# A change to a kernel

A Trainium2 kernel in Tile for eight cores. Each change is traced through the code before it is run; then its result is given, and at the end why.

## The inputs

From the reference program:

~~~python
kernel_name = 'mk_xattn_ffn_d1_seqx_r4_626ebd'
~~~

The reference program's inputs, by name, type and shape, before any split over the cores:

~~~text
x: bfloat16 [2, 512, 512]
ctx_512: bfloat16 [2, 1024, 128]
L0_xattn_Wq: bfloat16 [2048, 512]
L0_xattn_w_kc_q: bfloat16 [16, 128, 384]
L0_xattn_w_kc_kv: bfloat16 [16, 128, 128]
L0_xattn_W_qr: bfloat16 [16, 384, 64]
L0_xattn_W_kr: bfloat16 [16, 128, 64]
L0_xattn_Wo: bfloat16 [512, 2048]
L0_ffn_gate_w: bfloat16 [2048, 512]
L0_ffn_gate_b: bfloat16 [2048]
L0_ffn_val_w: bfloat16 [2048, 512]
L0_ffn_val_b: bfloat16 [2048]
L0_ffn_out_w: bfloat16 [512, 2048]
L0_ffn_out_b: bfloat16 [512]
~~~

## The kernel

This version passes the check below.

~~~python
import ml_dtypes
import numpy as np
import concourse.bass as bass
import concourse.tile as tile
from concourse import mybir
from concourse.libnrt import PhysicalAddress, logical_to_physical_core_id
from concourse.kernels.custom_comms.operand import get_peer_info
BF = mybir.dt.bfloat16
F8 = mybir.dt.float8e4
F32 = mybir.dt.float32
OP = mybir.AluOpType
AF = mybir.ActivationFunctionType
AX = mybir.AxisListType
ET = mybir.EngineType
HS = ("core_b", "hbm")
ALL = ("core_a", "core_b", "hbm")
ZLO = 1e-20
ZHI = 1e30
GE = (ET.PE, ET.DVE, ET.Activation, ET.Pool, ET.SP)
MAGIC = 12582912.0
GROUP = [list(range(8))]
def input_shard_spec():
    return {
        "x": ("core_a", None, None),
        "ctx_512": ("core_a", None, None),
        "L0_xattn_Wq": (HS, None),
        "L0_xattn_w_kc_q": (HS, None, None),
        "L0_xattn_w_kc_kv": (HS, None, None),
        "L0_xattn_W_qr": (HS, None, None),
        "L0_xattn_W_kr": (HS, None, None),
        "L0_xattn_Wo": (None, HS),
        "L0_ffn_gate_w": (ALL, None),
        "L0_ffn_val_w": (ALL, None),
        "L0_ffn_out_w": (None, ALL),
    }
def _q_tables():
    inv = (1.0 / 10000.0 ** (np.arange(0, 384, 2, dtype=np.float32) / np.float32(384))).astype(np.float32)
    f = np.arange(512, dtype=np.float32)[:, None] * inv[None, :]
    sin = np.repeat(np.sin(f), 2, axis=-1).T
    cos = np.repeat(np.cos(f), 2, axis=-1).T
    sp = np.concatenate([sin[192:], -sin[:192]], axis=0)
    t = np.stack([cos.reshape(3, 128, 512), sp.reshape(3, 128, 512)])
    return np.ascontiguousarray(t.transpose(2, 1, 0, 3)).astype(ml_dtypes.bfloat16)
def _kv_tables():
    inv = (1.0 / 10000.0 ** (np.arange(0, 128, 2, dtype=np.float32) / np.float32(128))).astype(np.float32)
    f = np.arange(1024, dtype=np.float32)[:, None] * inv[None, :]
    sin = np.repeat(np.sin(f), 2, axis=-1)
    cos = np.repeat(np.cos(f), 2, axis=-1)
    sg = np.concatenate([-sin[:, :64], sin[:, 64:]], axis=1)
    t = np.stack([cos, sg]).reshape(2, 128, 8, 128)
    return np.ascontiguousarray(t.transpose(1, 0, 2, 3)).astype(ml_dtypes.bfloat16)
def _route(arm, r):
    lg = arm.logical - arm.logical % 8 + r
    pa = PhysicalAddress.from_phys(logical_to_physical_core_id(lg, arm.node_id_4), node_id=arm.node_id_4)
    return get_peer_info(arm.pa, pa)
def _some_engines(mask, n, start):
    bits = [i for i in range(16) if mask >> i & 1]
    return sum(1 << bits[(start + k) % len(bits)] for k in range(n))
def kernel(tc: tile.TileContext, ins: dict, outs: list) -> None:
    nc = tc.nc
    V, A, T, G, SP = nc.vector, nc.scalar, nc.tensor, nc.gpsimd, nc.sync
    out = outs[0]
    qtab_d = nc.inline_tensor(_q_tables(), name="qtab")
    kvtab_d = nc.inline_tensor(_kv_tables(), name="kvtab")
    ident_d = nc.inline_tensor(np.eye(128).astype(ml_dtypes.bfloat16), name="identc")
    with (
        tc.tile_pool(name="w", bufs=1) as W,
        tc.tile_pool(name="work", bufs=2) as K,
        tc.tile_pool(name="ptp", bufs=4) as PTP,
        tc.tile_pool(name="ps_s", bufs=3, space=bass.MemoryType.PSUM) as PS,
        tc.tile_pool(name="ps_a", bufs=1, space=bass.MemoryType.PSUM) as PA,
        tc.tile_pool(name="ps_c", bufs=3, space=bass.MemoryType.PSUM) as PC,
        tc.manual_schedule(engines={ET.PE, ET.DVE, ET.Activation, ET.SP, ET.Pool}),
    ):
        xt = W.tile([128, 4, 512], BF, name="xt", tag="e6")
        xr = ins["x"][0, :, :].rearrange("(t p) d -> p t d", p=128)
        ident = W.tile([128, 128], BF, name="ident")
        wq = W.tile([128, 4, 512], BF, name="wq", tag="e7")
        wqs = ins["L0_xattn_Wq"][:, :].rearrange("(h p) d -> p h d", p=128)
        wqr = W.tile([128, 4, 3, 64], BF, name="wqr")
        wkr = W.tile([128, 4, 64], BF, name="wkr")
        wkcq = W.tile([128, 4, 384], BF, name="wkcq")
        wkcqs = ins["L0_xattn_w_kc_q"][:, :, :].rearrange("h k q -> k h q")
        ctx = W.tile([128, 8, 128], BF, name="ctx")
        kvtab = W.tile([128, 2, 8, 128], BF, name="kvtab_s", tag="e8")
        qtab = W.tile([128, 3, 2, 512], BF, name="qtab_s", tag="e1")
        SP.dma_start(out=xt[:, 0, :], in_=xr[:, 0, :])
        A.dma_start(out=xt[:, 1, :], in_=xr[:, 1, :])
        SP.dma_start(out=wq[:, 0, :], in_=wqs[:, 0, :])
        A.dma_start(out=ident[:], in_=ident_d[:])
        SP.dma_start(out=xt[:, 2, :], in_=xr[:, 2, :])
        A.dma_start(out=xt[:, 3, :], in_=xr[:, 3, :])
        SP.dma_start(out=ctx[:], in_=ins["ctx_512"][0, :, :].rearrange("(p b) d -> p b d", p=128))
        SP.dma_start(out=wqr[:], in_=ins["L0_xattn_W_qr"][:, :, :].rearrange("h (p c) r -> p h c r", c=3))
        SP.dma_start(out=wkr[:], in_=ins["L0_xattn_W_kr"][:, :, :].rearrange("h d r -> d h r"))
        SP.dma_start(out=kvtab[:], in_=kvtab_d[:])
        SP.dma_start(out=wkcq[:, 0, :], in_=wkcqs[:, 0, :])
        for c in range(3):
            SP.dma_start(out=qtab[:, c, :, :], in_=qtab_d[:, c, :, :])
        SP.dma_start(out=wq[:, 1:4, :], in_=wqs[:, 1:4, :])
        SP.dma_start(out=wkcq[:, 1:4, :], in_=wkcqs[:, 1:4, :])
        wgv = W.tile([128, 2, 2, 512], BF, name="wgv", tag="e2")
        for i, n in enumerate(("L0_ffn_gate_w", "L0_ffn_val_w")):
            SP.dma_start(out=wgv[:, i, :, :], in_=ins[n][:, :].rearrange("(j p) d -> p j d", p=128))
        wout = W.tile([128, 4, 256], BF, name="wout")
        SP.dma_start(out=wout[:], in_=ins["L0_ffn_out_w"][:, :].rearrange("(o p) h -> p o h", p=128))
        wkv = W.tile([128, 4, 128], BF, name="wkv")
        SP.dma_start(out=wkv[:], in_=ins["L0_xattn_w_kc_kv"][:, :, :].rearrange("h k d -> k h d"))
        wo = W.tile([128, 4, 512], BF, name="wo")
        SP.dma_start(out=wo[:], in_=ins["L0_xattn_Wo"][:, :].rearrange("(o p) h -> p o h", p=128))
        pid = SP.partition_id()
        grp = SP.snap(pid % 4)
        xown = W.tile([128, 512], BF, name="xown")
        SP.dma_start(out=xown[:], in_=ins["x"][0, bass.ds(grp * 128, 128), :])
        gbr = W.tile([2, 2048], BF, name="gbr")
        vb = W.tile([128, 2048], BF, name="vb")
        ob = W.tile([128, 512], BF, name="ob")
        SP.dma_start(out=ob[:], in_=ins["L0_ffn_out_b"][:].unsqueeze(0).partition_broadcast(128))
        SP.dma_start(out=gbr[:], in_=ins["L0_ffn_gate_b"][:].unsqueeze(0).partition_broadcast(2))
        SP.dma_start(out=vb[:], in_=ins["L0_ffn_val_b"][:].unsqueeze(0).partition_broadcast(128))
        negh = W.tile([128, 4], F32, name="negh")
        V.memset(negh[:], -0.5)
        onesf = W.tile([128, 128], F32, name="onesf")
        V.memset(onesf[:], 1.0)
        c128 = W.tile([128, 1], F32, name="c128")
        V.memset(c128[:], 128.0)
        wz = W.tile([128, 512], BF, name="wz")
        V.memset(wz[:], 0.0)
        kvr = W.tile([128, 8, 136], BF, name="kvr")
        G.memset(kvr[:, :, 128:129], 1.0)
        dum = W.tile([128, 1], F32, name="dum")
        A.activation(out=dum[:], in_=negh[:, 0:1], func=AF.Exp)
        def psc(dt=F32):
            return PC.tile([128, 512] if dt == F32 else [128, 1024], dt, tag="c", name="psc")
        def warm(n, m=512, pool=None):
            if pool is None:
                wp = PA.tile([128, 512], F32, tag="av", name="wp")
            else:
                wp = PS.tile([128, 512], F32, tag="sc", name="wp")
            for _ in range(n):
                T.matmul(wp[:, 0:m], lhsT=wz[:, 0:128], rhs=wz[:, 0:m], start=True, stop=True)
        def a4(ap, a=4):
            return ap.rearrange("p (a b) -> p a b", a=a)
        def ecopy(eng, dst, srct):
            if eng is A:
                A.copy(out=dst, in_=srct)
            else:
                V.tensor_copy(out=dst, in_=srct)
        wqc = W.tile([128, 4, 512], BF, name="wqc", tag="e5")
        wqm = W.tile([128, 4], F32, name="wqm")
        wqT = W.tile([128, 4, 512], BF, name="wqT")
        wqrT = W.tile([128, 2, 448], BF, name="wqrT")
        wkrT = W.tile([128, 2, 128], BF, name="wkrT")
        wfold = W.tile([128, 4, 6, 128], BF, name="wfold")
        woT = W.tile([128, 4, 512], BF, name="woT")
        vo = W.tile([128, 4, 512], BF, name="vo")
        starts = [0, 128, 256, 192, 320, 64]
        def wq_tr(h, eng=None):
            pt = psc(BF)
            for d in range(4):
                T.transpose(pt[:, d * 128 : (d + 1) * 128], wqc[:, h, d * 128 : (d + 1) * 128], ident[:])
            if eng is V:
                V.tensor_copy(out=wqT[:, :, h * 128 : (h + 1) * 128], in_=a4(pt[:, 0:512]))
            else:
                A.copy(out=wqT[:, :, h * 128 : (h + 1) * 128], in_=a4(pt[:, 0:512]))
        def rope_tr(p, eng):
            pt = psc(BF)
            for c in range(3):
                for j in range(2):
                    T.transpose(
                        pt[64 * j : 64 * j + 64, c * 128 : (c + 1) * 128], wqr[:, 2 * p + j, c, :], ident[:]
                    )
            T.transpose(
                pt[:, 384:512], wkr[:, 2 * p : 2 * p + 2, :].rearrange("p h r -> p (h r)"), ident[:]
            )
            ecopy(eng, wqrT[:, p, 0:384].rearrange("p (a c) -> p c a", c=3), a4(pt[:, 0:384], 3))
            ecopy(eng, wkrT[:, p, :], pt[:, 384:512])
            ecopy(eng, wqrT[:, p, 384:448], wqrT[:, p, 0:64])
        def fold(h, eng):
            lo = 64 * (h % 2)
            for part in range(2):
                pf = psc()
                for c in range(3):
                    s0 = starts[part * 3 + c]
                    T.matmul(
                        pf[:, c * 128 : (c + 1) * 128],
                        lhsT=wqrT[lo : lo + 64, h // 2, s0 : s0 + 128],
                        rhs=wkrT[lo : lo + 64, h // 2, :], start=True, stop=True,
                    )
                dst = wfold[:, h, part * 3 : part * 3 + 3, :]
                if eng is A:
                    A.copy(out=dst, in_=a4(pf[:, 0:384], 3))
                else:
                    V.tensor_copy(out=dst, in_=a4(pf[:, 0:384], 3))
        def vo_tr(h, eng):
            pt = psc(BF)
            for o in range(4):
                T.transpose(pt[:, o * 128 : (o + 1) * 128], wo[:, o, h * 128 : (h + 1) * 128], ident[:])
            ecopy(eng, woT[:, h, :], pt[:, 0:512])
        def vo_mm(h, eng):
            pf = psc()
            T.matmul(pf[:], lhsT=wkv[:, h, :], rhs=woT[:, h, :], start=True, stop=True)
            ecopy(eng, vo[:, h, :], pf[:])
        lnT = W.tile([128, 4, 512], BF, name="lnT", tag="f1")
        qpT = W.tile([128, 4, 512], BF, name="qpT")
        st_q = {}
        def qhk(h):
            pq = psc()
            for d in range(4):
                T.matmul(
                    pq[:], lhsT=wqT[:, d, h * 128 : (h + 1) * 128], rhs=lnT[:, d, :], start=d == 0, stop=d == 3
                )
            qT = K.tile([128, 512], BF, name="qT")
            A.copy(out=qT[:], in_=pq[:])
            st_q["qT"] = qT
            st_q["u"] = K.tile([128, 3, 2, 512], BF, name="u")
        def qbig(h, c):
            pb = psc()
            T.matmul(pb[:], lhsT=wkcq[:, h, c * 128 : (c + 1) * 128], rhs=st_q["qT"][:], start=True, stop=True)
            qb = K.tile([128, 512], BF, name="qb")
            A.copy(out=qb[:], in_=pb[:])
            for k in range(2):
                V.tensor_tensor(out=st_q["u"][:, c, k, :], in0=qb[:], in1=qtab[:, c, k, :], op=OP.mult)
        def qrot(h, cs):
            if 0 in cs:
                st_q["pq2"] = psc()
            pq2 = st_q["pq2"]
            for c in cs:
                for k in range(2):
                    T.matmul(
                        pq2[:], lhsT=wfold[:, h, k * 3 + c, :], rhs=st_q["u"][:, c, k, :],
                        start=k + c == 0, stop=k + c == 3,
                    )
            if 2 in cs:
                V.tensor_tensor(out=qpT[:, h, :], in0=pq2[:], in1=rbc[:], op=OP.mult)
        mv = W.tile([128, 4, 2], F32, name="mv")
        ve = W.tile([128, 4], F32, name="ve")
        rstd = W.tile([128, 4], F32, name="rstd")
        rbc = W.tile([128, 512], F32, name="rbc")
        identf = W.tile([128, 128], F32, name="identf")
        def ln_stats(t):
            st = K.tile([128, 6], F32, name="st")
            V.bn_stats(out=st[:], in_=xt[:, t, :])
            V.bn_aggr(out=mv[:, t, :], in_=st[:])
        def ln_rstd():
            V.tensor_scalar(out=ve[:], in0=mv[:, :, 1], scalar1=1e-5, scalar2=None, op0=OP.add)
            G.tensor_tensor(out=rstd[:], in0=ve[:], in1=negh[:], op=OP.pow)
        def ln_bcast():
            pr = psc()
            for t in range(4):
                T.matmul(
                    pr[:, t * 128 : (t + 1) * 128], lhsT=rstd[:, t : t + 1].broadcast_to([128, 128]), rhs=identf[:],
                    start=True, stop=True,
                )
            A.copy(out=rbc[:], in_=pr[:])
        def x_tr(t):
            pt = psc(BF)
            for d in range(4):
                T.transpose(pt[:, d * 128 : (d + 1) * 128], xt[:, t, d * 128 : (d + 1) * 128], ident[:])
            A.copy(out=lnT[:, :, t * 128 : (t + 1) * 128], in_=a4(pt[:, 0:512]))
        pq0 = PS.tile([128, 512], F32, tag="sc", name="pq0")
        def qhk0(t):
            for d in range(4):
                T.matmul(
                    pq0[:, t * 128 : (t + 1) * 128], lhsT=wqT[:, d, 0:128], rhs=lnT[:, d, t * 128 : (t + 1) * 128],
                    start=d == 0, stop=d == 3,
                )
        ln_stats(0)
        ln_stats(1)
        stw = K.tile([128, 6], F32, name="st")
        mvw = W.tile([128, 2], F32, name="mvw")
        V.bn_stats(out=stw[:], in_=wq[:, 0, :])
        V.bn_aggr(out=mvw[:], in_=stw[:])
        V.tensor_scalar(out=wqc[:, 0, :], in0=wq[:, 0, :], scalar1=mvw[:, 0:1], scalar2=None, op0=OP.subtract)
        V.tensor_copy(out=identf[:], in_=ident[:])
        ln_stats(2)
        ln_stats(3)
        ln_rstd()
        kt = W.tile([128, 8, 128], BF, name="kt")
        kc = W.tile([128, 8, 128], BF, name="kc")
        G.tensor_tensor(out=kt[:, :, 0:64], in0=ctx[:, :, 64:128], in1=kvtab[:, 1, :, 0:64], op=OP.mult)
        fall = [W.tile([128, 8, 256], BF, name="fall%d" % f) for f in range(2)]
        G.memset(fall[0][:], 0.0)
        warm(6)
        x_tr(0)
        x_tr(1)
        warm(1)
        x_tr(2)
        wq_tr(0)
        x_tr(3)
        warm(1)
        for t in range(4):
            qhk0(t)
        st_q["qT"] = K.tile([128, 512], BF, name="qT")
        st_q["u"] = K.tile([128, 3, 2, 512], BF, name="u")
        A.copy(out=st_q["qT"][:], in_=pq0[:])
        rope_tr(0, A)
        warm(1)
        V.tensor_tensor(out=kt[:, :, 64:128], in0=ctx[:, :, 0:64], in1=kvtab[:, 1, :, 64:128], op=OP.mult)
        V.tensor_tensor(out=kc[:], in0=ctx[:], in1=kvtab[:, 0, :, :], op=OP.mult)
        qbig(0, 0)
        V.tensor_tensor(out=kvr[:, :, 0:128], in0=kc[:], in1=kt[:], op=OP.add)
        kvrT = W.tile([128, 1024], BF, name="kvrT")
        qbig(0, 1)
        fold(0, A)
        qbig(0, 2)
        ln_bcast()
        pk = psc(BF)
        for b in range(8):
            T.transpose(pk[:, b * 128 : (b + 1) * 128], kvr[:, b, 0:128], ident[:])
        A.copy(out=kvrT[:, 0:512], in_=pk[:, 0:512])
        qrot(0, (0, 1, 2))
        A.copy(out=kvrT[:, 512:1024], in_=pk[:, 512:1024])
        rope_tr(1, A)
        def wq_center(h):
            junk = K.tile([128, 1024], BF, name="junk", tag="ka")
            A.activation(out=junk[:, 0:512], in_=wq[:, h, :], func=AF.Identity, accum_out=wqm[:, h : h + 1])
            eng = V if h == 1 else G
            eng.tensor_scalar(
                out=wqm[:, h : h + 1], in0=wqm[:, h : h + 1], scalar1=1.0 / 512, scalar2=None, op0=OP.mult
            )
            eng.tensor_scalar(
                out=wqc[:, h, :], in0=wq[:, h, :], scalar1=wqm[:, h : h + 1], scalar2=None, op0=OP.subtract
            )
        wq_center(1)
        G.memset(fall[1][:], 0.0)
        wsrc = (wgv[:, 0, :, :], wgv[:, 1, :, :], wout[:, :, :])
        asum = W.tile([128, 3], F32, name="asum")
        hp = W.tile([128, 3], F32, name="hp")
        hn = W.tile([128, 3], F32, name="hn")
        gsc = W.tile([128, 3], F32, name="gsc")
        wgvT = W.tile([128, 2, 4, 256], BF, name="wgvT")
        woutT = W.tile([128, 2, 512], BF, name="woutT")
        wgvA = [W.tile([128, 8, 4, 256], BF, name="wgvA%d" % i) for i in range(2)]
        woutA = W.tile([128, 8, 2, 512], BF, name="woutA")
        def gam_sum(i, eng):
            if eng is A:
                junk = K.tile([128, 1024], BF, name="junk", tag="ka")
                A.activation(
                    out=junk[:], in_=wsrc[i].rearrange("p a b -> p (a b)"), func=AF.Abs,
                    accum_out=asum[:, i : i + 1],
                )
                return
            V.tensor_reduce(
                out=asum[:, i : i + 1], in_=wsrc[i].rearrange("p a b -> p (a b)"), axis=AX.X, op=OP.add,
                apply_absolute_value=True,
            )
        gall = W.tile([16, 8, 3], F32, name="gall")
        def gam_send():
            pg = psc()
            T.matmul(pg[0:16, 0:3], lhsT=onesf[:, 0:16], rhs=asum[:], start=True, stop=True)
            gs = W.tile([16, 3], F32, name="gs")
            V.tensor_copy(out=gs[:], in_=pg[0:16, 0:3])
            with tc.collective(replica_groups=GROUP, shared_outs=[gall[:]], sems=1) as cc:
                inc = cc.remote_dma_broadcast_einops(
                    gall[:], gs[:], remote_sem=cc.sems[0], repeat="R p f -> S p R f"
                )
                cc.wait_inc(cc.sems[0], inc, acquire=[gall[:]])
        def gam_get():
            pg2 = psc()
            T.matmul(
                pg2[:, 0:24], lhsT=onesf[0:16, :], rhs=gall[:].rearrange("p a b -> p (a b)"), start=True, stop=True
            )
            gam = W.tile([128, 3], F32, name="gam")
            V.tensor_reduce(out=gam[:], in_=pg2[:, 0:24].rearrange("p (r f) -> p f r", f=3), axis=AX.X, op=OP.add)
            V.tensor_scalar(
                out=gam[:], in0=gam[:], scalar1=1.0 / (16 * 2048 * 512), scalar2=1e-5, op0=OP.mult, op1=OP.max
            )
            V.tensor_scalar(out=hp[:], in0=gam[:], scalar1=0.5, scalar2=None, op0=OP.mult)
            V.tensor_scalar(out=hn[:], in0=gam[:], scalar1=-0.5, scalar2=None, op0=OP.mult)
            V.tensor_scalar(out=gsc[:], in0=gam[:], scalar1=1.0 / 127.0, scalar2=None, op0=OP.mult)
        st_w = {}
        def tern_q(i):
            sf = wsrc[i].rearrange("p a b -> p (a b)")
            lo = K.tile([128, 1024], BF, name="tlo", tag="ka")
            hi = K.tile([128, 1024], BF, name="thi", tag="kc")
            qw = K.tile([128, 1024], BF, name="qw", tag="kb")
            V.tensor_scalar(out=lo[:], in0=sf, scalar1=hn[:, i : i + 1], scalar2=None, op0=OP.is_lt)
            V.tensor_scalar(out=hi[:], in0=sf, scalar1=hp[:, i : i + 1], scalar2=None, op0=OP.is_gt)
            V.tensor_tensor(out=qw[:], in0=hi[:], in1=lo[:], op=OP.subtract)
            st_w[i] = qw
        def tern_t(i):
            qw = st_w[i]
            pt = psc(BF)
            if i < 2:
                for d in range(4):
                    for j in range(2):
                        T.transpose(
                            pt[:, d * 256 + j * 128 : d * 256 + (j + 1) * 128],
                            qw[:, j * 512 + d * 128 : j * 512 + (d + 1) * 128], ident[:],
                        )
                V.tensor_copy(out=wgvT[:, i, :, :].rearrange("p a b -> p (a b)"), in_=pt[:])
            else:
                for j in range(2):
                    for o in range(4):
                        T.transpose(
                            pt[:, j * 512 + o * 128 : j * 512 + (o + 1) * 128],
                            qw[:, o * 256 + j * 128 : o * 256 + (j + 1) * 128], ident[:],
                        )
                V.tensor_copy(out=woutT[:].rearrange("p a b -> p (a b)"), in_=pt[:])
        def gather(dst, srct):
            with tc.collective(replica_groups=GROUP, shared_outs=[dst], sems=1) as cc:
                inc = cc.remote_dma_broadcast_einops(dst, srct, remote_sem=cc.sems[0], repeat="R p f -> S p R f")
                cc.wait_inc(cc.sems[0], inc, acquire=[dst])
        def gather_w(i):
            gather(
                wgvA[i][:].rearrange("p r b c -> p r (b c)"), wgvT[:, i, :, :].rearrange("p b c -> p (b c)")
            )
        def gather_o():
            gather(woutA[:].rearrange("p r a b -> p r (a b)"), woutT[:].rearrange("p a b -> p (a b)"))
        ctxA = W.tile([128, 4, 3, 128], BF, name="ctxA")
        ctxB = W.tile([128, 512], BF, name="ctxB")
        zA = W.tile([128, 3, 4], F32, name="zA")
        zB = W.tile([128, 4], F32, name="zB")
        st_a = {}
        def S(h, lb):
            sc = PS.tile([128, 512], F32, tag="sc", name="sc")
            T.matmul(sc[:], lhsT=kvrT[:, lb * 128 : (lb + 1) * 128], rhs=qpT[:, h, :], start=True, stop=True)
            pe = PTP.tile([128, 512], BF, name="pe")
            A.activation(out=pe[:], in_=sc[:], func=AF.Exp)
            st_a[lb] = pe
        def AV(h, lb):
            if lb == 0:
                st_a["av"] = PA.tile([128, 4, 256], F32, tag="av", name="av")
            av = st_a["av"]
            for sb in range(4):
                T.matmul(
                    av[:, sb, 0:129], lhsT=st_a[lb][:, sb * 128 : (sb + 1) * 128], rhs=kvr[:, lb, 0:129],
                    start=lb == 0 and sb % 2 == 0, stop=lb == 7 and sb % 2 == 1,
                )
        def norm(h):
            av = st_a["av"]
            rz = K.tile([128, 4], F32, name="rz")
            V.reciprocal(out=rz[:], in_=av[:, :, 128])
            cn = K.tile([128, 4, 128], BF, name="cn")
            for f in range(2) if h == 3 else [slice(0, 4)]:
                fs = slice(2 * f, 2 * f + 2) if h == 3 else f
                n = 2 if h == 3 else 4
                V.tensor_tensor(
                    out=cn[:, fs, :], in0=av[:, fs, 0:128],
                    in1=rz[:, fs].unsqueeze(2).broadcast_to([128, n, 128]), op=OP.mult,
                )
            V.tensor_copy(out=zA[:, h, :] if h < 3 else zB[:], in_=av[:, :, 128])
            st_a["cn"] = cn
        def cn_tr(h):
            pt = psc(BF)
            for sb in range(4):
                T.transpose(pt[:, sb * 128 : (sb + 1) * 128], st_a["cn"][:, sb, :], ident[:])
            V.tensor_copy(out=ctxA[:, :, h, :], in_=a4(pt[:, 0:512]))
        def run(fs):
            for f in fs:
                f[0](*f[1:])
        rcA = W.tile([128, 4, 3, 128], BF, name="rcA")
        rcB = W.tile([128, 4, 128], BF, name="rcB")
        voA = []
        st_c = {}
        def open_group():
            voA.extend(W.tile([128, 4, 512], BF, name="voA%d" % g, tag=t) for g, t in enumerate(("e6", "e7", "e5", "e8")))
            st_c["cm"] = tc.collective(
                replica_groups=GROUP, shared_outs=[rcA[:], rcB[:]] + [v[:] for v in voA], sems=3, stream="p"
            )
            st_c["cc"] = st_c["cm"].__enter__()
        def group_send(i, srcf, dstf):
            cc = st_c["cc"]
            for arm in tc.SwitchCoreId([ET.Pool], n=128):
                r = arm.logical % 8
                base = r - r % 4
                trs = []
                for j in range(4):
                    pi = _route(arm, base + j)
                    trs.append(
                        bass.RemoteDMATransfer(
                            dma_engine_mask=_some_engines(pi.peer_dma_mask, 4, 4 * j),
                            srcs=[srcf(j)],
                            dsts=[bass.Dst(dstf(r % 4), rid=pi.peer_routing_id, pnc=pi.peer_pid,
                                           write_sem=cc.sems[i].sem)],
                        )
                    )
                cc.remote_dma_fused(trs)
        def vo_send():
            open_group()
            group_send(
                0, lambda j: vo[:].rearrange("p a b -> p (a b)"), lambda g: voA[g][:].rearrange("p a b -> p (a b)")
            )
        zst = {}
        def guard(z, n, tag):
            c1 = W.tile([128, n], F32, name="zc1" + tag)
            c2 = W.tile([128, n], F32, name="zc2" + tag)
            zcn = W.tile([128, 1], F32, name="zcn" + tag)
            V.tensor_scalar(out=c1[:], in0=z, scalar1=ZLO, scalar2=None, op0=OP.is_ge)
            V.scalar_tensor_tensor(
                out=c2[:], in0=z, scalar=ZHI, in1=c1[:], op0=OP.is_le, op1=OP.mult, accum_out=zcn[:]
            )
            zst[tag] = zcn
        def flag(tag):
            pz = PC.tile([128, 512], F32, tag="c", name="pz")
            T.matmul(pz[0:1, 0:1], lhsT=zst[tag][:], rhs=onesf[:, 0:1], start=True, stop=True)
            zi = W.tile([1, 1], mybir.dt.int32, name="zi" + tag)
            V.tensor_copy(out=zi[:], in_=pz[0:1, 0:1])
            zst[tag] = zi
        def fallback(off, qs, dst):
            m2 = K.tile([128, 2], F32, name="m2")
            nm = K.tile([128, 1], F32, name="nm")
            for f in range(2):
                sc = PC.tile([128, 512], F32, tag="c", name="scf")
                T.matmul(sc[:], lhsT=qs, rhs=kvrT[:, 512 * f : 512 * f + 512], start=True, stop=True)
                V.tensor_reduce(out=m2[:, f : f + 1], in_=sc[:], axis=AX.X, op=OP.max)
            V.tensor_reduce(out=nm[:], in_=m2[:], axis=AX.X, op=OP.max)
            V.tensor_scalar(out=nm[:], in0=nm[:], scalar1=-1.0, scalar2=None, op0=OP.mult)
            pf = K.tile([128, 1024], BF, name="pf", tag="ka")
            for f in range(2):
                sc = PC.tile([128, 512], F32, tag="c", name="scf")
                T.matmul(sc[:], lhsT=qs, rhs=kvrT[:, 512 * f : 512 * f + 512], start=True, stop=True)
                A.activation(out=pf[:, 512 * f : 512 * f + 512], in_=sc[:], func=AF.Exp, bias=nm[:])
            pT = psc(BF)
            for lb in range(8):
                T.transpose(pT[:, lb * 128 : (lb + 1) * 128], pf[:, lb * 128 : (lb + 1) * 128], ident[:])
            pfT = K.tile([128, 1024], BF, name="pfT", tag="kb")
            V.tensor_copy(out=pfT[:], in_=pT[:])
            avf = psc()
            for lb in range(8):
                T.matmul(
                    avf[:, 0:129], lhsT=pfT[:, lb * 128 : (lb + 1) * 128], rhs=kvr[:, lb, 0:129],
                    start=lb == 0, stop=lb == 7,
                )
            rzf = K.tile([128, 1], F32, name="rzf")
            V.reciprocal(out=rzf[:], in_=avf[:, 128:129])
            cnf = K.tile([128, 128], BF, name="cnf")
            V.tensor_scalar(out=cnf[:], in0=avf[:, 0:128], scalar1=rzf[:], scalar2=None, op0=OP.mult)
            pc = psc(BF)
            T.transpose(pc[:, 0:128], cnf[:], ident[:])
            V.tensor_copy(out=dst, in_=pc[:, 0:128])
        def redo(tag, full, hs):
            good = nc.values_load(zst[tag][0:1, 0:1], engines=GE, min_val=0, max_val=full)
            with tc.If(good < full):
                with tc.For_i(0, 4, 1) as it:
                    off = it * 128
                    for h in hs:
                        if h == 3:
                            dst = ctxB[:, bass.ds(off, 128)]
                        else:
                            dst = ctxA[:].rearrange("p a b c -> p (a b c)")[:, bass.ds(it * 384 + h * 128, 128)]
                        fallback(off, qpT[:, h, bass.ds(off, 128)], dst)
        def guard_a():
            guard(zA[:].rearrange("p a b -> p (a b)"), 12, "a")
        def send_a():
            redo("a", 1536, (0, 1, 2))
            group_send(
                1, lambda j: ctxA[:, j, :, :].rearrange("p a b -> p (a b)"),
                lambda g: rcA[:, g, :, :].rearrange("p a b -> p (a b)"),
            )
        fills = {
            0: {2: [(wq_tr, 1, V), (wq_center, 2), (gam_sum, 0, V), (gam_sum, 1, V)],
                4: [(fold, 1, V), (gam_sum, 2, A)], 9: [(wq_tr, 2), (gam_send,), (vo_tr, 0, V)]},
            1: {2: [(fold, 2, V), (wq_center, 3)], 4: [(gam_get,), (tern_q, 0)], 8: [(tern_t, 0), (gather_w, 0)],
                9: [(wq_tr, 3), (vo_mm, 0, A)]},
            2: {2: [(fold, 3, V), (vo_tr, 1, V)], 3: [(vo_mm, 1, V)], 4: [(vo_tr, 2, A)], 5: [(vo_mm, 2, V)],
                8: [(vo_tr, 3, A)], 9: [(vo_mm, 3, V), (vo_send,)]},
            3: {2: [(tern_q, 1)], 4: [(tern_t, 1)], 3: [(tern_q, 2), (guard_a,)], 5: [(flag, "a")], 6: [(tern_t, 2)], 8: [(send_a,)]},
        }
        for h in range(4):
            def fill(k):
                run(fills[h].get(k, []))
            more = h < 3
            for lb in range(3):
                S(h, lb)
            if h > 0:
                cn_tr(h - 1)
            if 0 < h < 3:
                qhk(h + 1)
            fill(2)
            AV(h, 0)
            S(h, 3)
            fill(3)
            AV(h, 1)
            if h == 0:
                qhk(h + 1)
            S(h, 4)
            fill(4)
            if more:
                qbig(h + 1, 0)
            AV(h, 2)
            S(h, 5)
            fill(5)
            if more:
                qbig(h + 1, 1)
            AV(h, 3)
            S(h, 6)
            fill(6)
            if more:
                qbig(h + 1, 2)
            AV(h, 4)
            S(h, 7)
            if more:
                qrot(h + 1, (0, 1))
            AV(h, 5)
            if more:
                qrot(h + 1, (2,))
            fill(8)
            AV(h, 6)
            fill(9)
            AV(h, 7)
            norm(h)
        guard(zB[:], 4, "b")
        for f in range(2):
            warm(2 - f, pool=PS)
            pt = PS.tile([128, 1024], BF, tag="sc", name="pt3")
            for k in range(2):
                T.transpose(pt[:, k * 128 : (k + 1) * 128], st_a["cn"][:, 2 * f + k, :], ident[:])
            ecopy((A, V)[f], ctxB[:, 256 * f : 256 * f + 256], pt[:, 0:256])
        flag("b")
        redo("b", 512, (3,))
        group_send(2, lambda j: ctxB[:, j * 128 : (j + 1) * 128], lambda g: rcB[:, g, :])
        st_c["cc"].wait_inc(st_c["cc"].sems[0], 16, acquire=[v[:] for v in voA])
        st_c["cc"].wait_inc(st_c["cc"].sems[1], 16, acquire=[rcA[:]])
        st_c["cc"].wait_inc(st_c["cc"].sems[2], 16, acquire=[rcB[:]])
        st_c["cm"].__exit__(None, None, None)
        gather_w(1)
        gather_o()
        A.activation(out=dum[:], in_=negh[:, 0:1], func=AF.Silu)
        xs = psc()
        T.matmul(xs[:], lhsT=ident[:], rhs=xown[:], start=True, stop=False)
        for g in range(4):
            for h in range(3):
                T.matmul(xs[:], lhsT=rcA[:, g, h, :], rhs=voA[g][:, h, :], start=False, stop=False)
        for g in range(4):
            T.matmul(xs[:], lhsT=rcB[:, g, :], rhs=voA[g][:, 3, :], start=False, stop=g == 3)
        st2 = W.tile([128, 6], F32, name="st2")
        mv2 = W.tile([128, 2], F32, name="mv2")
        V.bn_stats(out=st2[:], in_=xs[:])
        V.bn_aggr(out=mv2[:], in_=st2[:])
        ve2 = W.tile([128, 1], F32, name="ve2")
        rs2 = W.tile([128, 1], F32, name="rs2")
        rl2 = W.tile([128, 1], F32, name="rl2")
        r127 = W.tile([128, 1], F32, name="r127")
        V.tensor_scalar(out=ve2[:], in0=mv2[:, 1:2], scalar1=1e-5, scalar2=None, op0=OP.add)
        G.tensor_tensor(out=rs2[:], in0=ve2[:], in1=negh[:, 0:1], op=OP.pow)
        G.tensor_scalar(out=rl2[:], in0=rs2[:], scalar1=127.0 * 1e5, scalar2=None, op0=OP.mult)
        xc = W.tile([128, 512], F32, name="xc", tag="e5")
        V.tensor_scalar(out=xc[:], in0=xs[:], scalar1=mv2[:, 0:1], scalar2=None, op0=OP.subtract)
        mx = W.tile([128, 1], F32, name="mx")
        V.tensor_reduce(out=mx[:], in_=xc[:], axis=AX.X, op=OP.max, apply_absolute_value=True)
        imx = W.tile([128, 1], F32, name="imx")
        V.reciprocal(out=imx[:], in_=mx[:])
        sx = W.tile([128, 1], F32, name="sx")
        V.tensor_scalar(out=sx[:], in0=imx[:], scalar1=127.0, scalar2=rl2[:], op0=OP.mult, op1=OP.min)
        warm(17)
        xq = W.tile([128, 512], BF, name="xq")
        xq1 = W.tile([128, 512], F32, name="xq1", tag="e4")
        xqT = W.tile([128, 4, 128], BF, name="xqT")
        xb = W.tile([128, 512], F32, name="xb", tag="e8")
        sls = [slice(0, 256), slice(256, 512)]
        for sl in sls:
            V.tensor_scalar(out=xq1[:, sl], in0=xc[:, sl], scalar1=sx[:], scalar2=127.0, op0=OP.mult, op1=OP.min)
        for sl in sls:
            V.tensor_scalar(out=xq1[:, sl], in0=xq1[:, sl], scalar1=-128.0, scalar2=MAGIC, op0=OP.max, op1=OP.add)
        for sl in sls:
            V.tensor_scalar(out=xq[:, sl], in0=xq1[:, sl], scalar1=MAGIC, scalar2=None, op0=OP.subtract)
        gx = W.tile([128, 1], F32, name="gx")
        V.tensor_scalar(out=gx[:], in0=mx[:], scalar1=rs2[:], scalar2=1e-5, op0=OP.mult, op1=OP.max)
        sgv = W.tile([128, 2], F32, name="sgv")
        V.tensor_scalar(out=sgv[:], in0=gsc[:, 0:2], scalar1=gx[:], scalar2=None, op0=OP.mult)
        for f in range(2):
            pt = psc(BF)
            for d in range(2):
                T.transpose(
                    pt[:, d * 128 : (d + 1) * 128], xq[:, f * 256 + d * 128 : f * 256 + (d + 1) * 128], ident[:]
                )
            A.copy(out=xqT[:, 2 * f : 2 * f + 2, :].rearrange("p a b -> p (a b)"), in_=pt[:, 0:256])
        warm(2)
        isg = W.tile([128, 1], F32, name="isg")
        V.reciprocal(out=isg[:], in_=sgv[:, 0:1])
        hl = W.tile([128, 2], BF, name="hl")
        V.tensor_copy(out=hl[:, 0:1], in_=isg[:])
        V.tensor_tensor(out=hl[:, 1:2], in0=isg[:], in1=hl[:, 0:1], op=OP.subtract)
        hlT = W.tile([2, 128], BF, name="hlT")
        hh = W.tile([128, 4, 512], F32, name="hh", tag="e1")
        hm = W.tile([128, 5], F32, name="hm")
        hf = hh[:].rearrange("p a b -> p (a b)")
        x3 = W.tile([128, 512], F32, name="x3", tag="e4")
        A.copy(out=x3[:], in_=xs[:])
        G.tensor_tensor(out=xb[:], in0=x3[:], in1=ob[:], op=OP.add)
        chunks = ((0, 512), (512, 512), (1024, 512), (1536, 256), (1792, 256))
        def hmax(c):
            c0, w = chunks[c]
            V.tensor_reduce(
                out=hm[:, c : c + 1], in_=hf[:, c0 : c0 + w], axis=AX.X, op=OP.max, apply_absolute_value=True
            )
        for c, (c0, w) in enumerate(chunks):
            cs = slice(c0, c0 + w)
            ga = PS.tile([128, 512], F32, tag="sc", name="ga")
            va = psc()
            def wsl(i, d):
                if w == 512:
                    return wgvA[i][:, 2 * c : 2 * c + 2, d, :]
                return wgvA[i][:, c0 // 256, d, :]
            def val_mm():
                for d in range(4):
                    T.matmul(va[:, 0:w], lhsT=xqT[:, d, :], rhs=wsl(1, d), start=d == 0, stop=d == 3)
            if c < 3:
                val_mm()
            if c == 0:
                ph = psc(BF)
                T.transpose(ph[0:2, 0:128], hl[:], ident[:])
                V.tensor_copy(out=hlT[:], in_=ph[0:2, 0:128])
            for d in range(4):
                T.matmul(ga[:, 0:w], lhsT=xqT[:, d, :], rhs=wsl(0, d), start=d == 0, stop=False)
            T.matmul(ga[:, 0:w], lhsT=hlT[:], rhs=gbr[:, cs], start=False, stop=True)
            if c >= 3:
                val_mm()
            g2 = K.tile([128, 512], F32, name="g2", tag="kb")
            v1 = K.tile([128, 512], F32, name="v1", tag="kc")
            A.activation(out=g2[:, 0:w], in_=ga[:, 0:w], func=AF.Silu, scale=sgv[:, 0:1])
            V.scalar_tensor_tensor(
                out=v1[:, 0:w], in0=va[:, 0:w], scalar=sgv[:, 1:2], in1=vb[:, cs], op0=OP.mult, op1=OP.add
            )
            if c > 0:
                hmax(c - 1)
            V.tensor_tensor(out=hf[:, cs], in0=g2[:, 0:w], in1=v1[:, 0:w], op=OP.mult)
        hmax(4)
        mh = W.tile([128, 1], F32, name="mh")
        V.tensor_reduce(out=mh[:], in_=hm[:], axis=AX.X, op=OP.max)
        imh = W.tile([128, 1], F32, name="imh")
        V.reciprocal(out=imh[:], in_=mh[:])
        sh = W.tile([128, 1], F32, name="sh")
        V.tensor_scalar(out=sh[:], in0=imh[:], scalar1=127.0, scalar2=127.0 * 1e5, op0=OP.mult, op1=OP.min)
        warm(13)
        hqT = W.tile([128, 16, 128], BF, name="hqT", tag="f1")
        po = [PA.tile([128, 512], F32, tag="av", name="po2a"), PS.tile([128, 512], F32, tag="sc", name="po2b")]
        q1 = [K.tile([128, 512], F32, name="q1", tag=("ka", "kb", "kb", "kc")[c]) for c in range(4)]
        hq = [K.tile([128, 512], BF, name="hq", tag=("qT", "qT", "qb", "qb")[c]) for c in range(4)]
        pts = {}
        def q_r(c):
            A.activation(out=q1[c][:], in_=hh[:, c, :], func=AF.Relu, scale=sh[:], bias=c128[:])
        def q_v(c):
            if c == 0:
                for sl in sls:
                    V.tensor_scalar(
                        out=q1[0][:, sl], in0=hh[:, 0, sl], scalar1=sh[:], scalar2=127.0, op0=OP.mult, op1=OP.min
                    )
                for sl in sls:
                    V.tensor_scalar(
                        out=q1[0][:, sl], in0=q1[0][:, sl], scalar1=-128.0, scalar2=MAGIC, op0=OP.max, op1=OP.add
                    )
                for sl in sls:
                    V.tensor_scalar(out=hq[0][:, sl], in0=q1[0][:, sl], scalar1=MAGIC, scalar2=None, op0=OP.subtract)
            else:
                V.tensor_scalar(out=q1[c][:], in0=q1[c][:], scalar1=255.0, scalar2=MAGIC, op0=OP.min, op1=OP.add)
                V.tensor_scalar(
                    out=hq[c][:], in0=q1[c][:], scalar1=MAGIC + 128.0, scalar2=None, op0=OP.subtract
                )
        def q_t(c):
            pts[c] = psc(BF)
            for j in range(4):
                T.transpose(pts[c][:, j * 128 : (j + 1) * 128], hq[c][:, j * 128 : (j + 1) * 128], ident[:])
        def q_e(c, eng):
            dst = hqT[:, 4 * c : 4 * c + 4, :].rearrange("p a b -> p (a b)")
            if eng is A:
                A.copy(out=dst, in_=pts[c][:, 0:512])
            else:
                V.tensor_copy(out=dst, in_=pts[c][:, 0:512])
        def q_m(c):
            for f in range(2):
                for j in range(4):
                    k = 4 * c + j
                    T.matmul(
                        po[f][:, 0:256], lhsT=hqT[:, k, :], rhs=woutA[:, k // 2, k % 2, 256 * f : 256 * f + 256],
                        start=k == 0, stop=k == 15,
                    )
        def q_mm(ks):
            for k in ks:
                for f in range(2):
                    T.matmul(
                        po[f][:, 0:256], lhsT=hqT[:, k, :], rhs=woutA[:, k // 2, k % 2, 256 * f : 256 * f + 256],
                        start=k == 0, stop=k == 15,
                    )
        q_r(1)
        q_r(2)
        q_v(0)
        for f in range(2):
            pts[0] = psc(BF)
            for j in range(2):
                T.transpose(pts[0][:, j * 128 : (j + 1) * 128], hq[0][:, 256 * f + j * 128 : 256 * f + (j + 1) * 128],
                            ident[:])
            ecopy(A, hqT[:, 2 * f : 2 * f + 2, :].rearrange("p a b -> p (a b)"), pts[0][:, 0:256])
        q_r(3)
        q_v(1)
        q_v(2)
        warm(1, pool=PS)
        q_mm((0, 1))
        q_t(1)
        q_e(1, V)
        q_mm((2, 3))
        q_t(2)
        q_e(2, A)
        q_v(3)
        q_mm((4, 5, 6, 7))
        q_t(3)
        q_e(3, V)
        q_mm((8, 9, 10, 11))
        q_m(3)
        so = W.tile([128, 1], F32, name="so")
        V.tensor_scalar(out=so[:], in0=mh[:], scalar1=1e-5, scalar2=gsc[:, 2:3], op0=OP.max, op1=OP.mult)
        fin = W.tile([128, 2, 256], BF, name="fin")
        oview = out[:, :, :].rearrange("b (g p) d -> p (b g) d", p=128)
        for f in range(2):
            V.scalar_tensor_tensor(
                out=fin[:, f, :], in0=po[f][:, 0:256], scalar=so[:], in1=xb[:, 256 * f : 256 * f + 256],
                op0=OP.mult, op1=OP.add,
            )
        with tc.collective(
            replica_groups=GROUP, shared_outs=[fall[0][:], fall[1][:]], sems=2, stream="f"
        ) as cc:
            for arm in tc.SwitchCoreId([ET.Pool], n=128):
                r = arm.logical % 8
                pi = _route(arm, 0)
                for f in range(2):
                    cc.remote_dma(
                        fall[f][:, r, :], fin[:, f, :], remote_sem=cc.sems[f], pid=pi.peer_pid,
                        routing_id=pi.peer_routing_id,
                        dma_engine_mask=_some_engines(pi.peer_dma_mask, 8, 0),
                    )
                if r == 0:
                    for f in range(2):
                        cc.wait_inc(cc.sems[f], 64, acquire=[fall[f][:]])
        for f in range(2):
            (SP if f == 0 else A).dma_start(out=oview[:, :, 256 * f : 256 * f + 256], in_=fall[f][:])
~~~

## The check

Each version is built for the chip and then run in the instruction-level simulator with its race detector on. The run must end, and the outputs must be finite and agree with the reference within bounds. A version can fail by a data race, a semaphore race, a deadlock, NaN or inf, wrong values, a read of memory that it has not written, or a refusal by the build. The simulator fills memory that was never written with NaN and refuses most reads of bytes that still belong to an earlier tile. Tile gives a tile its slot at its first write; tiles of one tag take their slots in the order in which the code first writes them, while other ready work may be reordered; a deadlock over slots is found when the kernel is built.

## Change 1, to the kernel above

~~~diff
--- before.py
+++ after.py
@@ -411,7 +411,6 @@
         ctxA = W.tile([128, 4, 3, 128], BF, name="ctxA")
         ctxB = W.tile([128, 512], BF, name="ctxB")
         zA = W.tile([128, 3, 4], F32, name="zA")
-        zB = W.tile([128, 4], F32, name="zB")
         st_a = {}
         def S(h, lb):
             sc = PS.tile([128, 512], F32, tag="sc", name="sc")
@@ -432,6 +431,8 @@
             av = st_a["av"]
             rz = K.tile([128, 4], F32, name="rz")
             V.reciprocal(out=rz[:], in_=av[:, :, 128])
+            if h == 3:
+                guard(av[:, :, 128], 4, "b")
             cn = K.tile([128, 4, 128], BF, name="cn")
             for f in range(2) if h == 3 else [slice(0, 4)]:
                 fs = slice(2 * f, 2 * f + 2) if h == 3 else f
@@ -440,7 +441,8 @@
                     out=cn[:, fs, :], in0=av[:, fs, 0:128],
                     in1=rz[:, fs].unsqueeze(2).broadcast_to([128, n, 128]), op=OP.mult,
                 )
-            V.tensor_copy(out=zA[:, h, :] if h < 3 else zB[:], in_=av[:, :, 128])
+            if h < 3:
+                V.tensor_copy(out=zA[:, h, :], in_=av[:, :, 128])
             st_a["cn"] = cn
         def cn_tr(h):
             pt = psc(BF)
@@ -454,10 +456,12 @@
         rcB = W.tile([128, 4, 128], BF, name="rcB")
         voA = []
         st_c = {}
+        w1v = wgvA[1][:].rearrange("p r b c -> p r (b c)")
+        wov = woutA[:].rearrange("p r a b -> p r (a b)")
         def open_group():
             voA.extend(W.tile([128, 4, 512], BF, name="voA%d" % g, tag=t) for g, t in enumerate(("e6", "e7", "e5", "e8")))
             st_c["cm"] = tc.collective(
-                replica_groups=GROUP, shared_outs=[rcA[:], rcB[:]] + [v[:] for v in voA], sems=3, stream="p"
+                replica_groups=GROUP, shared_outs=[rcA[:], rcB[:], w1v, wov] + [v[:] for v in voA], sems=5, stream="p"
             )
             st_c["cc"] = st_c["cm"].__enter__()
         def group_send(i, srcf, dstf):
@@ -477,6 +481,9 @@
                         )
                     )
                 cc.remote_dma_fused(trs)
+        def wcast(i, dst, srct):
+            cc = st_c["cc"]
+            cc.remote_dma_broadcast_einops(dst, srct, remote_sem=cc.sems[3 + i], repeat="R p f -> S p R f")
         def vo_send():
             open_group()
             group_send(
@@ -492,32 +499,34 @@
                 out=c2[:], in0=z, scalar=ZHI, in1=c1[:], op0=OP.is_le, op1=OP.mult, accum_out=zcn[:]
             )
             zst[tag] = zcn
-        def flag(tag):
+        def flag(tag, eng):
             pz = PC.tile([128, 512], F32, tag="c", name="pz")
             T.matmul(pz[0:1, 0:1], lhsT=zst[tag][:], rhs=onesf[:, 0:1], start=True, stop=True)
             zi = W.tile([1, 1], mybir.dt.int32, name="zi" + tag)
-            V.tensor_copy(out=zi[:], in_=pz[0:1, 0:1])
+            ecopy(eng, zi[:], pz[0:1, 0:1])
             zst[tag] = zi
-        def fallback(off, qs, dst):
+        def fallback(off, qs, dst, pp):
+            def fps(dt=F32):
+                return pp[0].tile([128, 512] if dt == F32 else [128, 1024], dt, tag=pp[1], name="fps")
             m2 = K.tile([128, 2], F32, name="m2")
             nm = K.tile([128, 1], F32, name="nm")
             for f in range(2):
-                sc = PC.tile([128, 512], F32, tag="c", name="scf")
+                sc = fps()
                 T.matmul(sc[:], lhsT=qs, rhs=kvrT[:, 512 * f : 512 * f + 512], start=True, stop=True)
                 V.tensor_reduce(out=m2[:, f : f + 1], in_=sc[:], axis=AX.X, op=OP.max)
             V.tensor_reduce(out=nm[:], in_=m2[:], axis=AX.X, op=OP.max)
             V.tensor_scalar(out=nm[:], in0=nm[:], scalar1=-1.0, scalar2=None, op0=OP.mult)
             pf = K.tile([128, 1024], BF, name="pf", tag="ka")
             for f in range(2):
-                sc = PC.tile([128, 512], F32, tag="c", name="scf")
+                sc = fps()
                 T.matmul(sc[:], lhsT=qs, rhs=kvrT[:, 512 * f : 512 * f + 512], start=True, stop=True)
                 A.activation(out=pf[:, 512 * f : 512 * f + 512], in_=sc[:], func=AF.Exp, bias=nm[:])
-            pT = psc(BF)
+            pT = fps(BF)
             for lb in range(8):
                 T.transpose(pT[:, lb * 128 : (lb + 1) * 128], pf[:, lb * 128 : (lb + 1) * 128], ident[:])
             pfT = K.tile([128, 1024], BF, name="pfT", tag="kb")
             V.tensor_copy(out=pfT[:], in_=pT[:])
-            avf = psc()
+            avf = fps()
             for lb in range(8):
                 T.matmul(
                     avf[:, 0:129], lhsT=pfT[:, lb * 128 : (lb + 1) * 128], rhs=kvr[:, lb, 0:129],
@@ -527,7 +536,7 @@
             V.reciprocal(out=rzf[:], in_=avf[:, 128:129])
             cnf = K.tile([128, 128], BF, name="cnf")
             V.tensor_scalar(out=cnf[:], in0=avf[:, 0:128], scalar1=rzf[:], scalar2=None, op0=OP.mult)
-            pc = psc(BF)
+            pc = fps(BF)
             T.transpose(pc[:, 0:128], cnf[:], ident[:])
             V.tensor_copy(out=dst, in_=pc[:, 0:128])
         def redo(tag, full, hs):
@@ -540,7 +549,7 @@
                             dst = ctxB[:, bass.ds(off, 128)]
                         else:
                             dst = ctxA[:].rearrange("p a b c -> p (a b c)")[:, bass.ds(it * 384 + h * 128, 128)]
-                        fallback(off, qpT[:, h, bass.ds(off, 128)], dst)
+                        fallback(off, qpT[:, h, bass.ds(off, 128)], dst, (PS, "sc") if tag == "b" else (PC, "c"))
         def guard_a():
             guard(zA[:].rearrange("p a b -> p (a b)"), 12, "a")
         def send_a():
@@ -556,7 +565,8 @@
                 9: [(wq_tr, 3), (vo_mm, 0, A)]},
             2: {2: [(fold, 3, V), (vo_tr, 1, V)], 3: [(vo_mm, 1, V)], 4: [(vo_tr, 2, A)], 5: [(vo_mm, 2, V)],
                 8: [(vo_tr, 3, A)], 9: [(vo_mm, 3, V), (vo_send,)]},
-            3: {2: [(tern_q, 1)], 4: [(tern_t, 1)], 3: [(tern_q, 2), (guard_a,)], 5: [(flag, "a")], 6: [(tern_t, 2)], 8: [(send_a,)]},
+            3: {2: [(guard_a,)], 3: [(flag, "a", V)], 5: [(send_a,), (tern_q, 1)], 6: [(tern_q, 2)],
+                9: [(tern_t, 1)]},
         }
         for h in range(4):
             def fill(k):
@@ -601,30 +611,40 @@
             fill(9)
             AV(h, 7)
             norm(h)
-        guard(zB[:], 4, "b")
+        xs = psc()
+        T.matmul(xs[:], lhsT=ident[:], rhs=xown[:], start=True, stop=False)
+        flag("b", A)
+        def xs_mm(g, h):
+            T.matmul(
+                xs[:], lhsT=rcA[:, g, h, :] if h < 3 else rcB[:, g, :], rhs=voA[g][:, h, :], start=False,
+                stop=g == 3 and h == 3,
+            )
+        cc = st_c["cc"]
+        cc.wait_inc(cc.sems[0], 16, acquire=[v[:] for v in voA])
+        cc.wait_inc(cc.sems[1], 16, acquire=[rcA[:]])
         for f in range(2):
-            warm(2 - f, pool=PS)
+            if f == 0:
+                for h in range(3):
+                    xs_mm(0, h)
+            else:
+                xs_mm(1, 0)
             pt = PS.tile([128, 1024], BF, tag="sc", name="pt3")
             for k in range(2):
                 T.transpose(pt[:, k * 128 : (k + 1) * 128], st_a["cn"][:, 2 * f + k, :], ident[:])
             ecopy((A, V)[f], ctxB[:, 256 * f : 256 * f + 256], pt[:, 0:256])
-        flag("b")
         redo("b", 512, (3,))
         group_send(2, lambda j: ctxB[:, j * 128 : (j + 1) * 128], lambda g: rcB[:, g, :])
-        st_c["cc"].wait_inc(st_c["cc"].sems[0], 16, acquire=[v[:] for v in voA])
-        st_c["cc"].wait_inc(st_c["cc"].sems[1], 16, acquire=[rcA[:]])
-        st_c["cc"].wait_inc(st_c["cc"].sems[2], 16, acquire=[rcB[:]])
-        st_c["cm"].__exit__(None, None, None)
-        gather_w(1)
-        gather_o()
+        wcast(0, wgvA[1][:].rearrange("p r b c -> p r (b c)"), wgvT[:, 1, :, :].rearrange("p b c -> p (b c)"))
+        for g in range(1, 4):
+            for h in range(3):
+                if g > 1 or h > 0:
+                    xs_mm(g, h)
+        tern_t(2)
+        wcast(1, woutA[:].rearrange("p r a b -> p r (a b)"), woutT[:].rearrange("p a b -> p (a b)"))
+        cc.wait_inc(cc.sems[2], 16, acquire=[rcB[:]])
+        for g in range(4):
+            xs_mm(g, 3)
         A.activation(out=dum[:], in_=negh[:, 0:1], func=AF.Silu)
-        xs = psc()
-        T.matmul(xs[:], lhsT=ident[:], rhs=xown[:], start=True, stop=False)
-        for g in range(4):
-            for h in range(3):
-                T.matmul(xs[:], lhsT=rcA[:, g, h, :], rhs=voA[g][:, h, :], start=False, stop=False)
-        for g in range(4):
-            T.matmul(xs[:], lhsT=rcB[:, g, :], rhs=voA[g][:, 3, :], start=False, stop=g == 3)
         st2 = W.tile([128, 6], F32, name="st2")
         mv2 = W.tile([128, 2], F32, name="mv2")
         V.bn_stats(out=st2[:], in_=xs[:])
@@ -680,6 +700,9 @@
         x3 = W.tile([128, 512], F32, name="x3", tag="e4")
         A.copy(out=x3[:], in_=xs[:])
         G.tensor_tensor(out=xb[:], in0=x3[:], in1=ob[:], op=OP.add)
+        cc.wait_inc(cc.sems[3], 16, acquire=[w1v])
+        cc.wait_inc(cc.sems[4], 16, acquire=[wov])
+        st_c["cm"].__exit__(None, None, None)
         chunks = ((0, 512), (512, 512), (1024, 512), (1536, 256), (1792, 256))
         def hmax(c):
             c0, w = chunks[c]
~~~

### Trace

1. Hunks in order.
 - `zB` is removed. `norm(3)` calls `guard(av[:, :, 128], 4, "b")` on PSUM. The `zA` copy is kept for h<3 only.
 - The collective "p" takes two more shared outs (`w1v`, `wov`) and five semaphores. `wcast` broadcasts on `sems[3+i]`.
 - `flag` takes an engine. `fallback` takes a pool and tag.
 - The h=3 fills are reordered.
 - The tail: `xs` is opened early in tag "c", the waits on sems 0 and 1 move up, and the two gathers become `wcast`. `tern_t(2)` moves after `redo("b")`.
 - The waits on sems 3 and 4 and the `__exit__` move behind the `xb` add.

2. Guard on PSUM. `V.tensor_scalar(out=c1[:], in0=z, ...)` reads a [128,4] PSUM view into SBUF. `V.scalar_tensor_tensor(out=c2[:], in0=z, ..., in1=c1[:])` has one PSUM tensor and one SBUF tensor. The Trainium skill's PSUM page allows a VectorE instruction at most one PSUM tensor input, so both are legal. Column 128 of each of the four blocks is written by AV, whose output is `av[:, sb, 0:129]`. The last AV(3,7) comes before `norm(3)`. `guard` is defined after `norm` but called only at run time of the loop, so the name exists.

3. Does anything still read `zB`? Its users were the `norm` copy and `guard(zB[:], ...)`; both are gone.

4. Flag on ScalarE. `ecopy(eng, zi[:], pz[0:1, 0:1])` with A is an activation copy from PSUM fp32 to SBUF int32. The counts are at most 512 and exact in fp32. The PSUM rule about 4-byte writes does not touch an SBUF output. The Trainium skill does not say that a ScalarE int32 output is barred. `(flag, "a", V)` and `flag("b", A)` both pass the new argument.

5. h=3 fills. Fill 2 runs `guard_a`: `zA[:, 0..2, :]` were written by norms 0 to 2, all earlier. Fill 3 makes `zi` "a". Fill 5 runs `redo("a")` and send 1. `cn_tr(2)` ran at the head of h=3, so ctxA is complete. The send is on sems[1] in the group opened by `vo_send` at h=2 fill 9.

6. Tag "kb", two slots. `redo("a")` traces three `pfT` tiles, each read by its own eight matmuls before the next needs a slot; qw0 went with `tern_t(0)` at h=1. Then qw1 (fill 5) and qw2 (fill 6) take both slots. At fill 9 `tern_t(1)` reads qw1 and frees it. `redo("b")` traces one `pfT`: can it find a slot while qw2 still waits for `tern_t(2)`? It needs only one, and qw1's slot is free. qw2 is untouched by the loop, which traces one fallback body. Tags "ka" and "kc" are freed by the subtract in `tern_q`, so `pf` and later `q1` fit.

7. Tag "c", three banks. `xs` holds one from its first matmul until `A.copy(out=x3[:], in_=xs[:])`. Others in between are `pz`, `pt` of `tern_t(2)` and two `pt` for xqT, each evacuated right after; two banks serve them. `redo("b")` goes to `(PS, "sc")`: three banks, with only `pt3` there before, and each evacuated by `ecopy`. In one body the order is sc, sc, sc, sc, pT, avf, pc, each read before the third next. No slot cycle.

8. The xs group. Start is the `xown` matmul. The list is (0,0),(0,1),(0,2), then (1,0), then (1,1),(1,2), (2,0..2), (3,0..2), then (0..3, 3). That is 16 products, each once, with stop only on (3,3), the last issued. Could another `first_mm` clear its bits? The interleaved transposes and the `pz` matmul write other tiles, and two live tiles never share a bank, so the sum survives.

9. Waits before reads. `cc.wait_inc(cc.sems[0], 16, acquire=[v[:] for v in voA])` and the rcA wait stand before `xs_mm(0, 0)`. The rcB wait stands before the h=3 products. Counts: four senders with `_some_engines(..., 4, 4 * j)` give 4×4 = 16 per receiver, as before.

10. Cross-core order. Each core sends 0 at h=2 and 1 at h=3 before it waits on sems 0 and 1. Send 2 follows those waits and precedes the wait on sems[2]; both wcasts also precede the waits on sems 3 and 4. No core waits for something a peer sends only after the same wait, so no cycle forms.

11. Count of the wcasts. The old `gather` used the returned `inc`; now it is 16. Is 16 the whole arrival? Eight destinations spread over 16 DMA engines leave two engines each, and eight senders at two give 16. That split inside `remote_dma_broadcast_einops` is not printed; 16 agrees with the natural division. Semaphores 3 and 4 are separate, so one broadcast cannot fill the other's wait.

12. Sources and destinations of the wcasts. `wgvT[:, 1]` is written by `tern_t(1)` at fill 9, before wcast(0). `woutT` is written by `tern_t(2)` just before wcast(1). Neither is rewritten. wgvA[1] and woutA have no earlier user, and they are in `shared_outs` from the group's opening. They are read only by `val_mm` and `q_mm`/`q_m`, all after the waits that acquire `w1v` and `wov`.

13. Late exit. xc (tag e5) and xb (tag e8) reuse the slots of voA[2] and voA[3], and both are written before `__exit__`. Does the exit still hold voA? If it counted as an access, xb on Pool would wait for an instruction behind it, a deadlock at build. The printed lines give the arrival to `wait_inc(..., acquire=...)`; the last readers are the xs matmuls, which precede xc and xb through xs. What the exit itself emits is not printed. On memory alone the reuse is safe: all 16 increments for voA came before the matmuls.

14. No other collective opens while "p" is open: `gam_send` and `gather_w(0)` are at h=0 and h=1, and "f" opens after the exit.

15. Weighing. No certain fault was met. The riskiest new accesses are the wgvA[1] and woutA reads, closed by `cc.wait_inc(cc.sems[3], 16, acquire=[w1v])` and its twin. Remaining doubt lies in the unseen exit with tags e5 and e8 (deadlock) and in the constant 16. The forecast is that the version passes.

Verdict before the run: it passes the check (chance of passing: 71 in 100).

### Result

The version passed the check.

## Why change 1 passed

A near version deadlocked:

~~~text
concourse.bass_interp.DeadlockException: Deadlock detected!
Tile scf_1415 (needed by I-1400, BassTileConditionalBlock from kernel.py::542) is waiting for a slot of tag 'c' of pool 'ps_c' (bufs=3); only 1 of that tag's slots is held (by psc_1366), but this control-flow block can't start until as many are free as its body uses.
If the tiles on a line above must be live at the same time, raise bufs= for their tag or give some of them another tag.
Core 0, ins I-1457, BassTileSwitchBlock from kernel.py::469 deadlocked waiting for instruction I-1456, InstTensorCopy from kernel.py::539 to complete in instruction I-1457
[cut]
~~~

From that version to this one:

~~~diff
--- before.py
+++ after.py
@@ -506,9 +506,11 @@
             ecopy(eng, zi[:], pz[0:1, 0:1])
             zst[tag] = zi
-        def fallback(off, qs, dst):
+        def fallback(off, qs, dst, pp):
+            def fps(dt=F32):
+                return pp[0].tile([128, 512] if dt == F32 else [128, 1024], dt, tag=pp[1], name="fps")
             m2 = K.tile([128, 2], F32, name="m2")
             nm = K.tile([128, 1], F32, name="nm")
             for f in range(2):
-                sc = PC.tile([128, 512], F32, tag="c", name="scf")
+                sc = fps()
                 T.matmul(sc[:], lhsT=qs, rhs=kvrT[:, 512 * f : 512 * f + 512], start=True, stop=True)
                 V.tensor_reduce(out=m2[:, f : f + 1], in_=sc[:], axis=AX.X, op=OP.max)
@@ -517,13 +519,13 @@
             pf = K.tile([128, 1024], BF, name="pf", tag="ka")
             for f in range(2):
-                sc = PC.tile([128, 512], F32, tag="c", name="scf")
+                sc = fps()
                 T.matmul(sc[:], lhsT=qs, rhs=kvrT[:, 512 * f : 512 * f + 512], start=True, stop=True)
                 A.activation(out=pf[:, 512 * f : 512 * f + 512], in_=sc[:], func=AF.Exp, bias=nm[:])
-            pT = psc(BF)
+            pT = fps(BF)
             for lb in range(8):
                 T.transpose(pT[:, lb * 128 : (lb + 1) * 128], pf[:, lb * 128 : (lb + 1) * 128], ident[:])
             pfT = K.tile([128, 1024], BF, name="pfT", tag="kb")
             V.tensor_copy(out=pfT[:], in_=pT[:])
-            avf = psc()
+            avf = fps()
             for lb in range(8):
                 T.matmul(
@@ -535,5 +537,5 @@
             cnf = K.tile([128, 128], BF, name="cnf")
             V.tensor_scalar(out=cnf[:], in0=avf[:, 0:128], scalar1=rzf[:], scalar2=None, op0=OP.mult)
-            pc = psc(BF)
+            pc = fps(BF)
             T.transpose(pc[:, 0:128], cnf[:], ident[:])
             V.tensor_copy(out=dst, in_=pc[:, 0:128])
@@ -548,5 +550,5 @@
                         else:
                             dst = ctxA[:].rearrange("p a b c -> p (a b c)")[:, bass.ds(it * 384 + h * 128, 128)]
-                        fallback(off, qpT[:, h, bass.ds(off, 128)], dst)
+                        fallback(off, qpT[:, h, bass.ds(off, 128)], dst, (PS, "sc") if tag == "b" else (PC, "c"))
         def guard_a():
             guard(zA[:].rearrange("p a b -> p (a b)"), 12, "a")
~~~

The risky place is PSUM tag "c", which has three slots. `xs = psc()` now takes one before `redo("b", 512, (3,))`. It keeps it until `A.copy(out=x3[:], in_=xs[:])`, behind the products on `rcB`, which `group_send(2, ...)` fills from `ctxB` after the redo.

The deciding rule comes from the message: a control-flow block "can't start until as many are free as its body uses". In the near version `fallback` drew `scf`, `pT`, `avf` and `pc` from tag "c". One slot was held by `psc_1366` (`xs`, the one `psc()` tile whose last reader stands behind the redo), leaving two of three, so the body, which draws seven tiles from the tag, needs all three. The block I-1400 waited for a slot whose release stands behind the block. I-1457, likely the switch of the send, waited on I-1456, likely the copy into `dst`.

`fallback(..., (PS, "sc") if tag == "b" else (PC, "c"))` keeps it right. Only `pq0`, the score tiles and `pt3` use "sc" before the redo, and the copy into `st_q["qT"]`, the `Exp` and `ecopy` read them without waiting for the redo, so its three slots can all be free. `redo("a")` stays on "c", because `xs` is not yet open at fill 5. In the original kernel `xs` was opened after both redos. The near version's deadlock is one over slots, which is found when the kernel is built.

On a chip. No chip run of this version is shown, and a pass in the simulator leaves that open.

The trace in hindsight. The forecast was right. Step 7 decided it: it saw `xs` holding a "c" slot across the redo and the fallback on "sc". It argued from rotation inside the body, and did not name the rule that a block needs its slots free before it starts; step 15 then ranked the `wgvA[1]` and `woutA` reads as riskier. No step's conclusion fails here, though step 7's "only `pt3` there before" passes over the earlier `pq0` and score tiles on "sc", whose readers do not wait for the redo. Step 11 guessed the broadcast split; the settled two increments per sender, eight senders, give its 16. Step 13 left the exit open; the pass shows no deadlock with tags e5 and e8. Step 4's ScalarE copy to int32 also built and ran.

To carry over. When a PSUM tile is opened earlier and stays live across a Tile `If` or loop, count the free slots of every tag the block's body uses at the block's start, not only the rotation inside it.
